# A change to a kernel

A Trainium2 kernel in raw Bass. Each change is traced through the code before it is run; then its result is given, and at the end why.

## The inputs

The reference program's inputs, by name, type and shape:

~~~text
x: float32 [3125, 128]
src: int32 [103125]
dst: int32 [103125]
edge_attr_64: float32 [103125, 64]
L0_gnn_W1: float32 [128, 128]
L0_gnn_b1: float32 [128]
L0_gnn_W2: float32 [128, 128]
L0_gnn_b2: float32 [128]
L1_gnn_W_in: float32 [128, 128]
L1_gnn_b_in: float32 [128]
L1_gnn_W_out: float32 [128, 128]
L1_gnn_b_out: float32 [128]
L1_gnn_w_ih: float32 [384, 256]
L1_gnn_w_hh: float32 [384, 128]
L1_gnn_b_ih: float32 [384]
L1_gnn_b_hh: float32 [384]
L2_gnn_u: float32 [64, 64]
L2_gnn_w1: float32 [256, 256]
L2_gnn_b1: float32 [256]
L2_gnn_w2: float32 [256, 256]
L2_gnn_b2: float32 [256]
L2_gnn_w3: float32 [256, 128]
L2_gnn_b3: float32 [128]
L3_gnn_Ws0: float32 [128, 256]
L3_gnn_Wn0: float32 [128, 256]
L3_gnn_b0: float32 [256]
L3_gnn_Ws1: float32 [256, 128]
L3_gnn_Wn1: float32 [256, 128]
L3_gnn_b1: float32 [128]
~~~

## The kernel

This version passes the check below. Parts that the changes do not touch are left out, as marked.

~~~python
from contextlib import ExitStack
import concourse.bass as bass
from concourse import mybir
F32 = mybir.dt.float32
F32R = mybir.dt.float32r
BF16 = mybir.dt.bfloat16
FP16 = mybir.dt.float16
U8 = mybir.dt.uint8
I32 = mybir.dt.int32
ALU = mybir.AluOpType
ACT = mybir.ActivationFunctionType
AX = mybir.AxisListType
N = 3125
E = 103125
D = 128
DE = 64
LO, HI = 125, 25
# ... lines 18 to 37 left out
CH = 392
NC = 8
NP = CH * NC
# ... lines 41 to 50 left out
def gnn_program(nc, x, src, dst, edge_attr, p, out):
    with ExitStack() as ctx:
        def sb(name, shape, dt):
            return ctx.enter_context(nc.sbuf_tensor(name, shape, dt))
        def sem(name):
            return ctx.enter_context(nc.semaphore(name))
        counts = sb("counts", [LO, HI, NP], U8)
        xT = sb("xT", [D, NP], F32)
        eaT = sb("eaT", [D, NP], F32)
        rowb = sb("rowb", [D, NP], F32)
        wa = sb("wa", [D, HI * D], F32)
        wb = sb("wb", [D, HI * D], F32)
        f_hi_all = sb("f_hi", [D, HI, D], F32R)
        f_lo_all = sb("f_lo", [D, HI, D], F32R)
        stage_all = sb("stage", [D, 2 * NP], F32R)
        f_hi, f_lo, stage = f_hi_all[:LO, :, :], f_lo_all[:LO, :, :], stage_all[:LO, :]
        ident = sb("ident", [128, 128], F32)
# ... lines 68 to 74 stand in the diff
        tmp = sb("tmp", [D, 4, CH], F32)
        dis_col = sb("dis_col", [LO, HI], F32)
        in_inv = sb("in_inv", [LO, HI], F32)
        small = sb("small", [D, 16], F32)
        ones_bf = small[:, 11:12].bitcast(BF16)[:, 0:1]
        g_rows_r = sb("g_rows_r", [LO, 2 * D], F32R)[:, :]
        dis_tmp = tmp[:LO, 3, 0:HI]
        dis_rest = tmp[:LO, 3, 32:32 + HI]
        dis_part = tmp[:LO, 3, 64:64 + 3 * HI].bitcast(BF16)[:, 0:3 * HI].rearrange("p (k h) -> p k h", k=3)
        tmp_row = tmp[:LO, :, :].rearrange("p a b -> p (a b)")
        unlike_junk = tmp_row[:, 0:500].bitcast(U8)
        unlike = tmp_row[:, 600:640]
        corner = tmp_row[:, 640:640 + LO]
        bank = [ctx.enter_context(nc.psum_tensor(f"bank{i}", [128, 512], F32)) for i in range(8)]
# ... lines 89 to 92 left out
        before = free[:, 0:GP * NS * 2].bitcast(BF16).rearrange("p (g b) -> p g b", g=GP)
# ... lines 94 to 101 left out
        lists_i = wa[:LO, 0:NQ * 2 * SLOTS].bitcast(I32)
# ... lines 103 to 112 left out
        xT_bf = xT[:, :].bitcast(BF16)
        rowb_bf = rowb[:, :].bitcast(BF16)
        tmp_f = tmp[:, :, :].rearrange("p a b -> p (a b)")
# ... lines 116 to 123 left out
        def carve(n):
            at[0] += n
            return xT[:, at[0] - n:at[0]]
# ... lines 127 to 135 left out
        w_order = [f"wih{i}" for i in range(6)] + [f"whh{i}" for i in range(3)]
        wt = {n: wl1[:, (i + 3) * D:(i + 4) * D] for i, n in enumerate(w_order)}
        gate_w = wl1[:, 3 * D:9 * D]
        gate_pairs = gate_w.rearrange("p (g k n) -> p g k n", g=3, k=2)
        wt["L0_gnn_W1"], wt["L0_gnn_W2"] = wl3[:, 0:D], wl3[:, D:2 * D]
# ... lines 141 to 149 left out
        BIAS_AT, PARTS = 96, 3
        bias_rows = slice(BIAS_AT, BIAS_AT + 2 * PARTS)
        bias_f = wb[bias_rows, 17 * D:20 * D]
        bias_part = wb[bias_rows, 14 * D:17 * D].bitcast(BF16)[:, 0:3 * D]
        bias_bf = wl1[bias_rows, 0:3 * D].bitcast(BF16)[:, 0:3 * D]
        has_edges = eaT[bias_rows, :].bitcast(BF16)[:, 0:NP]
        edge_rows = eaT[bias_rows, :].bitcast(BF16)[:, NP:2 * NP]
        raw = wb[:, 0:11 * D].rearrange("p (w n) -> p w n", w=11)
# ... lines 158 to 163 stand in the diff
        g_rows = tmp[:LO, 0, 0:2 * D]
        g_idx = small[:LO, 12:13].bitcast(I32)
        g_key_i = small[:LO, 13:14].bitcast(I32)
        g_key = small[:LO, 14:15]
        g_bad = small[:, 6:7]
        g_most = small[:, 8:9]
# ... lines 170 to 173 left out
        s = {n: sem(n) for n in (
            "edges_in x_in w_in const_made last_made starts_made idx_made pool_w dve_w act_w "
            "slots_clean list_made list_t list_kept lo_hot key_hot dst_hot unit_made unit_kept ea_made ea_kept deg_in deg_out "
            "dis_split raw_in raw_t raw_kept xt_made xt_kept f_hi_made f_lo_made nodes_made set_d_ready set_d_used set_a_ready "
            "set_a_used sum_kept fm_done fm_kept fm_more pre_made gate_h norm_t norm_var norm_sd norm_scale norm_za norm_zd "
# ... lines 179 to 185 stand in the diff
        g_rounded = {k: sem(f"g_rounded{k}") for k in (1, 2, 3, 5, 6, 7)}
        g_rows_in = {k: sem(f"g_rows_in{k}") for k in (0, 1, 2, 3, 5, 6, 7)}
        out_done = [sem(f"out_done{b}") for b in range(3)]
        list_in = [sem(f"list_in{q}") for q in range(NQ)]
# ... lines 190 to 193 left out
        class Count:
            def __init__(self):
                self.n = 0
            def next(self):
                self.n += 1
                return self.n
# ... lines 200 to 205 left out
        def chunk(c):
            return slice(c * CH, (c + 1) * CH) if isinstance(c, int) else bass.ds(c * CH, CH)
# ... lines 208 to 314 left out
        def flag_of(eng):
            eng.wait_ge(s["flag_made"], 2)
# ... lines 317 to 398 left out
        def _(sp):
            def degrees_to_tiles(landed):
                for r in range(2):
                    sp.dma_start(dis_col[:, r:HI - 1:2], deg_d[0:PAIRED].rearrange("(h l r) -> r l h", l=LO, r=2)[r]).then_inc(landed, 16)
                sp.dma_start(dis_col[:, HI - 1:HI], deg_d[PAIRED:N].rearrange("(l a) -> l a", a=1)).then_inc(landed, 16)
# ... lines 404 to 407 left out
            for e in range(NE):
# ... lines 409 to 416 left out
                if e >= X_FROM and (e - X_FROM) % X_EVERY == 0 and (e - X_FROM) // X_EVERY <= PAIRS:
                    h = (e - X_FROM) // X_EVERY * 2
                    a, n = h * LO, min(2, HI - h)
                    sp.dma_start(wa[:LO, h * D:(h + n) * D], x[a:a + n * LO, :].rearrange("(p r) f -> p (r f)", r=n)).then_inc(s["x_in"], 16)
# ... lines 421 to 424 left out
            for r in range(2):
                sp.dma_start(dis_col[:, r:HI - 1:2], deg_d[0:PAIRED].rearrange("(h l r) -> r l h", l=LO, r=2)[r]).then_inc(s["deg_in"], 16)
# ... lines 427 to 435 left out
            sp.dma_start(dis_col[:, HI - 1:HI], deg_d[PAIRED:N].rearrange("(l a) -> l a", a=1)).then_inc(s["deg_in"], 16)
# ... lines 437 to 443 left out
            sp.wait_ge(s["fold_kept"], 2)
# ... lines 445 to 450 left out
            sp.wait_ge(s["gates_done"], 4 * NC - 2)
# ... lines 452 to 468 left out
        def _(pool):
# ... lines 470 to 479 left out
            nc.gpsimd.memset(cols[:, C_EPS:C_EPS + 1], EPS).then_inc(s["const_made"], 1)
# ... lines 481 to 498 left out
            pool.wait_ge(s["flag_part"], 1)
# ... lines 500 to 520 left out
        def _(act):
            def col_load(c, ap, n):
                act.dma_start(cols[0:ap.shape[0] // n, c:c + n], ap.rearrange("(k p) -> p k", k=n)).then_inc(s["w_in"], 16)
# ... lines 524 to 536 left out
            act.dma_start(cols[0:DE, C_U:C_U + 1], p["L2_gnn_u"][0:1, :].rearrange("a f -> f a")).then_inc(s["w_in"], 16)
            col_load(C_BIN, p["L1_gnn_b_in"], 1)
            col_load(C_BOUT, p["L1_gnn_b_out"], 1)
            act.dma_start(wt["L0_gnn_W1"], p["L0_gnn_W1"]).then_inc(s["w_in"], 16)
            act.dma_start(wt["L0_gnn_W2"], p["L0_gnn_W2"]).then_inc(s["w_in"], 16)
            act.wait_ge(s["const_made"], 7)
            nc.scalar.activation(small[:, 10:11], mean_w[:, :], ACT.Copy).then_inc(s["act_w"], 1)
            def keep_lists(q):
                for k, kept in enumerate((lo_list, key_list)):
                    act.wait_ge(s["list_t"], 2 * q + 2)
                    nc.scalar.activation(kept[:, q * QL:(q + 1) * QL, :],
                                         bank[7][:, :].bitcast(BF16)[:, k * 256:(k + 1) * 256].rearrange("p (j c) -> p c j", j=2)[:, 0:QL, :],
                                         ACT.Copy).then_inc(s["list_kept"], 1)
# ... lines 550 to 559 left out
            for g in range(NGP):
                for u, (ug, i, n) in enumerate(UNITS):
# ... lines 562 to 565 left out
                    nc.scalar.activation(counts[:, :, d0:d0 + n * BW],
                                         bank[u % UB][:LO, 0:n * BK].rearrange("p (d h) -> p h d", h=HI), ACT.Copy).then_inc(s["unit_kept"], 1)
# ... lines 568 to 571 left out
                nc.scalar.activation(eaT[0:DE + 1, 2 * g * EW:(2 * g + ne) * EW], bank[5 + g % 2][0:DE + 1, 0:ne * EW], ACT.Copy).then_inc(s["ea_kept"], 1)
# ... lines 573 to 575 left out
            for i, (g, n) in enumerate(GROUPS):
                act.wait_ge(s["xt_made"], i + 1)
                nc.scalar.activation(at_nodes(xT[:, g * LO:(g + n) * LO], n), by_node(bank[4 + i % 4][:, 0:n * LO], n), ACT.Copy).then_inc(s["xt_kept"], 1)
# ... lines 579 to 581 left out
            for g in range(3):
                n = 4 if g < 2 else 1
                act.wait_ge(s["raw_t"], g + 1)
                nc.scalar.activation(wl1[:, (3 + 4 * g) * D:(3 + 4 * g + n) * D], bank[g][:, 0:n * D], ACT.Copy).then_inc(s["raw_kept"], 1)
            xn = wa[:LO, :].rearrange("p (h f) -> p h f", h=HI)
            for i, (g, n) in enumerate(GROUPS):
                act.wait_ge(s["nodes_made"], i + 1)
                nc.scalar.activation(f_hi[:, g:g + n, :], xn[:, g:g + n, :], ACT.Copy).then_inc(s["f_hi_made"], 1)
            def keep_row(i):
                for k, (g, n) in enumerate(GROUPS):
                    act.wait_ge(s["row_made"], NGR * i + k + 1)
                    nc.scalar.activation(at_nodes(rowb[:, g * LO:(g + n) * LO], n), by_node(bank[4 + k % 4][:, 0:n * LO], n), ACT.Copy).then_inc(s["row_kept"], 1)
            act.wait_ge(s["fold_made"], 3)
            nc.scalar.activation(bias_f, bank[2][bias_rows, 0:3 * D], ACT.Copy).then_inc(s["bias_kept"], 1)
            for k, (g, n) in enumerate(((0, 4), (4, 2))):
                nc.scalar.activation(wl1[:, (3 + g) * D:(3 + g + n) * D], bank[k][:, 0:n * D], ACT.Copy).then_inc(s["fold_kept"], 1)
            keep_row(0)
            def widen_set(q, pair, h, u):
                c = pair * 2 + h
                m = h * 2 + u // 2
                act.wait_ge(s["set_a_used"], pair * 4 + (16 * q + m + 1))
                nc.scalar.activation(set_buffer(u, m), counts[:, SETS[u][0]:sum(SETS[u]), chunk(c)], ACT.Copy).then_inc(s["set_a_ready"], 1)
            def rest_of_sum(q, done=()):
# ... lines 605 to 609 left out
            def upper_halves(i):
                for k, (g, n) in enumerate(GROUPS):
                    act.wait_ge(s["nodes_made"], (1, 2)[i == 4] * NGR + k + 1)
                    nc.scalar.activation(f_hi[:, g:g + n, :], bank[4 + k % 4][:LO, 0:n * D].rearrange("p (h f) -> p h f", h=n),
                                         ACT.Copy).then_inc(s["f_hi_made"], 1)
            def deviations(i, part):
                n = n_place(i, part)
                act.wait_ge(s["norm_var"], parts_until(i, part))
                nc.scalar.activation(n["sd"], n["var"], ACT.Sqrt, bias=cols[:LO, C_EPS:C_EPS + 1], scale=1.0 / D).then_inc(s["norm_sd"], 1)
            def scaled(i, k):
# ... lines 620 to 625 left out
                for h in range(n):
                    last = nc.scalar.activation(z_group(i, k)[:, h, :], bank[NORM_BANK[i][k]][:LO, h * D:(h + 1) * D], ACT.Identity,
                                                scale=p["scale"][:, o + h:o + h + 1], bias=p["shift"][:, o + h:o + h + 1])
                last.then_inc(s["norm_za"], 1)
            def keep_back(i, k):
                g, n = GROUPS[k]
                act.wait_ge(s["norm_back"], NGR * i + k + 1)
                nc.scalar.activation(at_nodes(xT[:, g * LO:(g + n) * LO], n), by_node(bank[BACK_BANK[i][k]][:, 0:n * LO], n), ACT.Copy).then_inc(s["xt_a"], 1)
            def high_part(i, k):
                g, n = GROUPS[k]
                wait_scaled(act, i, k)
                nc.scalar.activation(f_hi[:, g:g + n, :], z_group(i, k), ACT.Copy).then_inc(s["f_hi_made"], 1)
            act.wait_ge(s["w_in"], 14 * 16)
            rest_of_sum(0)
            for c in range(NC):
                act.wait_ge(s["fm_done"], c + 1)
                nc.scalar.activation(wa[:, chunk(c)], bank[c % 2][:, 0:CH], ACT.Relu, bias=cols[:, C_B1:C_B1 + 1]).then_inc(s["fm_kept"], 1)
# ... lines 643 to 654 left out
            with act.If(taken):
                act.wait_ge(s["g_redo"], R_TILES + 4)
                nc.scalar.activation(n_whole("sd")[:, 0:20], n_whole("var")[:, 0:20], ACT.Sqrt, bias=cols[:LO, C_EPS:C_EPS + 1], scale=1.0 / D).then_inc(s["g_redo"], 1)
# ... lines 658 to 678 left out
            for c in range(NC):
                act.wait_ge(s["gates_done"], 4 * c + 1)
                if c >= 1:
                    act.wait_ge(s["gate_y"], c)
                nc.scalar.activation(tmp[:, 0, :], bank[0][:, 0:CH], ACT.Sigmoid, bias=cols[:, C_BR:C_BR + 1]).then_inc(s["gate_r"], 1)
                act.wait_ge(s["gates_done"], 4 * c + 2)
                nc.scalar.activation(tmp[:, 1, :], bank[1][:, 0:CH], ACT.Sigmoid, bias=cols[:, C_BZ:C_BZ + 1]).then_inc(s["gate_z"], 1)
                if c == 6:
                    scaled(1, 0)
                    scaled(1, 1)
                if c == 7:
# ... lines 690 to 696 stand in the diff
            def hidden(st, c):
                act.wait_ge(s["l2_h2" if st else "l2_h1"], c + 1)
                if c >= 2:
                    act.wait_ge(s["l2_y" if st else "l2_h2"], c - 1)
                bcol = C_L2B2 if st else C_L2BU
                for m in range(2):
                    last = nc.scalar.activation(l2_hidden(st, c, m), bank[2 * st + m][:, 0:CH], ACT.Identity, bias=cols[:, bcol + m:bcol + m + 1])
                last.then_inc(s["l2_b2" if st else "l2_b1"], 1)
            act.wait_ge(s["bu_made"], 1)
# ... lines 706 to 737 left out
            for c in range(NC):
                act.wait_ge(s["l3_h"], c + 1)
                for m in range(2):
                    last = nc.scalar.activation((wb, eaT)[m][:, chunk(c)], bank[2 * (c % 2) + m][:, 0:CH], ACT.Relu,
                                                bias=cols[:, C_L3B0 + m:C_L3B0 + m + 1])
# ... lines 743 to 758 left out
            with act.If(taken):
                act.wait_ge(s["g_redo"], R_NODES + 4)
                nc.scalar.activation(n_whole("sd"), n_whole("var"), ACT.Sqrt, bias=cols[:LO, C_EPS:C_EPS + 1], scale=1.0 / D).then_inc(s["g_redo"], 1)
        @block.vector
        def _(dve):
            landed = Count()
# ... lines 765 to 769 left out
            def compare(q0, q1):
                for g in range(GP):
                    nc.vector.tensor_scalar(before[:, g, q0:q1], block_no[:, q0:q1], last_dst[:, g:g + 1], None, ALU.is_gt).then_inc(s["before_made"], 1)
            def list_starts(q):
# ... lines 774 to 776 left out
                dve.wait_ge(s["dve_w"], landed.next())
                nc.vector.tensor_scalar(list_idx[:QL, q:q + 1], first_edge[:, q:q + 1], float(E - SLOTS), None, ALU.min).then_inc(s["idx_made"], 1)
            def edge_starts(b):
                q0, q1 = INDEX_BANKS[b]
                e0, e1 = q0 // BW, -(-q1 // BW)
                nc.vector.tensor_scalar(starts_f[:, e0:e1], bank[b][0:1, 0:q1 - q0:BW], float(GE), float(E - ECAP), ALU.mult, ALU.min).then_inc(s["dve_w"], 1)
                nc.vector.tensor_scalar(ends_f[:, e0:e1], bank[b][0:1, 0:q1 - q0:BW], 1.0, float(NG), ALU.add, ALU.min).then_inc(s["dve_w"], 1)
                dve.wait_ge(s["dve_w"], landed.next())
                nc.vector.tensor_copy(starts_i[:, e0:e1], starts_f[:, e0:e1]).then_inc(s["starts_made"], 1)
                landed.next()
            def make_lists(q):
# ... lines 788 to 790 left out
                nc.vector.tensor_scalar(half_i, l_src, -0.5, 0.5, ALU.add, ALU.mult).then_inc(s["dve_w"], 1)
                nc.vector.tensor_scalar(hi_i, l_src, 0.5 - LO, 0.5 / LO, ALU.add, ALU.mult).then_inc(s["dve_w"], 1)
                nc.vector.tensor_scalar(dst_25, l_dst, float(HI), key_base[:LO, q:q + 1], ALU.mult, ALU.add).then_inc(s["dve_w"], 1)
                for _ in range(3):
                    landed.next()
                dve.wait_ge(s["dve_w"], landed.n)
                nc.vector.scalar_tensor_tensor(half_i, l_src, -float(PAIRED // 2), half_i, ALU.add, ALU.max).then_inc(s["dve_w"], 1)
                nc.vector.scalar_tensor_tensor(dst_25, hi_i, 2.0, dst_25, ALU.mult, ALU.add).then_inc(s["dve_w"], 1)
# ... lines 799 to 802 left out
                dve.wait_ge(s["dve_w"], landed.n)
                nc.vector.scalar_tensor_tensor(src_odd, half_i, -2.0, l_src, ALU.mult, ALU.add).then_inc(s["dve_w"], 1)
                nc.vector.scalar_tensor_tensor(list_bf[:, q % 2, 0, :], hi_i, -float(LO), half_i, ALU.mult, ALU.add).then_inc(s["list_made"], 1)
                dve.wait_ge(s["dve_w"], landed.next())
# ... lines 807 to 814 left out
            nc.vector.tensor_tensor(unsorted, dst_i, dst_next, ALU.is_gt).then_inc(s["dve_w"], 1)
            dve.wait_ge(s["dve_w"], landed.n + 1)
            nc.vector.tensor_reduce(g_bad[:LO, :], unsorted, AX.X, ALU.max).then_inc(s["dve_w"], 1)
# ... lines 818 to 825 left out
            dve.wait_ge(s["dve_w"], landed.n)
            nc.vector.scalar_tensor_tensor(spans[:, 1:NE + 1], ends_f[:, 1:NE + 1], float(GE), starts_f[:, 0:NE], ALU.mult, ALU.subtract).then_inc(s["dve_w"], 1)
            dve.wait_ge(s["dve_w"], landed.next())
            nc.vector.tensor_reduce(g_most[0:1, :], spans[:, 1:NE + 1], AX.X, ALU.max).then_inc(s["dve_w"], 1)
# ... lines 830 to 832 left out
            dve.wait_ge(s["dve_w"], landed.n)
            nc.vector.scalar_tensor_tensor(g_bad[0:1, :], g_most[0:1, :], float(ECAP), g_bad[0:1, :], ALU.is_gt, ALU.max).then_inc(s["dve_w"], 1)
            landed.next()
            for g in range(NGP):
# ... lines 837 to 849 left out
                if g == NQ:
                    nc.vector.tensor_tensor(crowded[:QL, :], lists_i.rearrange("p (q s) -> p q s", q=NQ)[:, :, SLOTS - 1], past_block[:QL, :],
                                            ALU.is_lt).then_inc(s["dve_w"], 1)
                    dve.wait_ge(s["dve_w"], landed.next())
                    nc.vector.scalar_tensor_tensor(crowded[:QL, :], list_idx[:QL, :], float(E - SLOTS), crowded[:QL, :], ALU.is_ge, ALU.is_lt).then_inc(s["dve_w"], 1)
                    dve.wait_ge(s["dve_w"], landed.next())
                    nc.vector.tensor_reduce(g_most[:LO, :], crowded[:QL, :], AX.X, ALU.max).then_inc(s["dve_w"], 1)
                    dve.wait_ge(s["dve_w"], landed.next())
                    nc.vector.tensor_tensor(g_bad[:LO, :], g_bad[:LO, :], g_most[:LO, :], ALU.max).then_inc(s["flag_part"], 1)
# ... lines 859 to 871 left out
            nc.vector.memset(rowb[:, N:NP], 0.0).then_inc(s["pads_made"], 1)
            nc.vector.memset(xT[:, N:NP], 0.0).then_inc(s["pads_made"], 1)
            dve.wait_ge(s["deg_in"], 48)
            nc.vector.tensor_reduce(g_most[:LO, :], dis_col[:, :], AX.X, ALU.max).then_inc(s["dve_w"], 1)
            dve.wait_ge(s["dve_w"], landed.next())
            nc.vector.tensor_scalar(g_most[:LO, :], g_most[:LO, :], 120.0, None, ALU.is_gt).then_inc(s["dve_w"], 1)
            dve.wait_ge(s["dve_w"], landed.next())
            nc.vector.tensor_tensor(g_any[:LO, :], g_most[:LO, :], g_bad[:LO, :], ALU.max).then_inc(s["flag_part"], 1)
            dve.wait_ge(s["flag_made"], 1)
            nc.vector.tensor_scalar(g_flag, bank[3][0:1, 0:1], 0.0, None, ALU.is_gt).then_inc(s["flag_made"], 1)
            taken = flag_of(dve)
            general_one_hots(dve, 0, taken, lambda c: nc.vector.tensor_copy(eaT[0:DE + 1, chunk(c)], bank[c][0:DE + 1, 0:CH]))
            with dve.If(taken):
                dve.wait_ge(s["deg_again"], 64)
            nc.vector.tensor_scalar(in_inv[:, :], dis_col[:, :], 1.0, None, ALU.max).then_inc(s["dve_w"], 1)
            dve.wait_ge(s["dve_w"], landed.next())
            nc.vector.reciprocal(in_inv[:, :], in_inv[:, :]).then_inc(s["in_ready"], 1)
            nc.vector.tensor_scalar(dis_col[:, :], dis_col[:, :], 1.0, None, ALU.min).then_inc(s["dve_w"], 1)
            dve.wait_ge(s["dve_w"], landed.next())
            dve.wait_ge(s["sqrt_made"], 1)
            nc.vector.tensor_tensor(dis_col[:, :], dis_col[:, :], dis_tmp[:, :], ALU.mult).then_inc(s["dis_ready"], 1)
            dve.wait_ge(s["dis_ready"], 1)
            xn = wa[:LO, :].rearrange("p (h f) -> p h f", h=HI)
            dve.wait_ge(s["xt_kept"], NGR)
            for i, (g, n) in enumerate(GROUPS):
                nc.vector.tensor_tensor(xn[:, g:g + n, :], xn[:, g:g + n, :],
                                        dis_col[:, g:g + n].rearrange("p (h a) -> p h a", a=1).to_broadcast([LO, n, D]),
                                        ALU.mult).then_inc(s["nodes_made"], 1)
            def conv(q, pair, off, u):
                m = off * 3 + u // 2
                dve.wait_ge(s["set_d_used"], pair * 6 + (24 * q + m + 1))
                nc.vector.tensor_copy(set_buffer(u, m), counts[:, SETS[u][0]:sum(SETS[u]), chunk(pair * 2 + off)]).then_inc(s["set_d_ready"], 1)
# ... lines 904 to 906 left out
            nc.vector.tensor_copy(dis_part[:, 0, :], dis_col[:, :]).then_inc(s["dis_split"], 1)
            dve.wait_ge(s["dis_split"], 1)
            nc.vector.tensor_tensor(dis_rest, dis_col[:, :], dis_part[:, 0, :], ALU.subtract).then_inc(s["dis_split"], 1)
# ... lines 910 to 919 left out
                                        ALU.subtract).then_inc(s["f_lo_made"], 1)
            dve.wait_ge(s["const_made"], 7)
            for m, a in ((C_MIN, BIAS_AT), (C_MOUT, BIAS_AT + PARTS)):
                nc.vector.tensor_reduce(cols[:, m:m + 1], ident[:, a:a + PARTS], AX.X, ALU.add)
# ... lines 924 to 929 stand in the diff
                nc.vector.tensor_copy(bias_part, bias_f).then_inc(s["bias_split"], 1)
                dve.wait_ge(s["bias_split"], 1 if m is mid else 3)
                nc.vector.scalar_tensor_tensor(bias_f if m is mid else bias_bf, bias_part, m, bias_f, ALU.mult, ALU.subtract).then_inc(s["bias_split"], 1)
                dve.wait_ge(s["bias_split"], 2 if m is mid else 4)
            def neighbour_sum(q, dest, more=None, then=None, unrolled=False, first_last=True, squared=False, early=None):
                def keep(pair, off):
                    c = pair * 2 + off
                    if squared:
                        nc.vector.tensor_tensor(rowb[:, chunk(c)], rowb[:, chunk(c)], rowb[:, chunk(c)], ALU.mult).then_inc(s["rowb_sq"], 1)
                        dve.wait_ge(s["rowb_sq"], c + 1)
                    dve.wait_ge(s["set_d_used"], pair * 6 + (24 * q + 3 * off + 3 + 2))
                    kept = dest(c) if callable(dest) else dest[:, chunk(c)]
                    nc.vector.tensor_tensor(kept, bank[off][:, 0:CH], rowb[:, chunk(c)], ALU.mult).then_inc(s["sum_kept"], 1)
# ... lines 943 to 971 left out
            def statistics(i, k):
# ... lines 973 to 979 left out
                landed.next()
            def variances(i, part):
                n = n_place(i, part)
                even, odd = n["stats"][:, :, 1], n["stats"][:, :, 4]
                dve.wait_ge(s["dve_w"], landed.n)
# ... lines 985 to 987 left out
                dve.wait_ge(s["dve_w"], landed.next())
                nc.vector.tensor_tensor(n["gap"], n["gap"], n["gap"], ALU.mult).then_inc(s["dve_w"], 1)
                dve.wait_ge(s["dve_w"], landed.next())
                nc.vector.scalar_tensor_tensor(n["var"], n["gap"], D / 4.0, n["var"], ALU.mult, ALU.add).then_inc(s["norm_var"], 1)
            def scales(i, part):
# ... lines 993 to 995 left out
                dve.wait_ge(s["dve_w"], landed.next())
# ... lines 997 to 1008 left out
            def keep_back(i, k):
                g, n = GROUPS[k]
                dve.wait_ge(s["norm_back"], NGR * i + k + 1)
                nc.vector.tensor_copy(at_nodes(xT[:, g * LO:(g + n) * LO], n), by_node(bank[BACK_BANK[i][k]][:, 0:n * LO], n)).then_inc(s["xt_d"], 1)
# ... lines 1013 to 1016 left out
            def sum_times_factor(k, dest):
                general_one_hots(dve, k, taken,
                                 lambda c: nc.vector.tensor_tensor(dest[:, chunk(c)], bank[c][:, 0:CH], rowb[:, chunk(c)], ALU.mult))
            dve.wait_ge(s["row_kept"], NGR)
            dve.wait_ge(s["pads_made"], 2)
            def compared(j):
# ... lines 1023 to 1028 left out
                if g is not None:
                    own = counts[:, 2 * h:2 * h + 2, 2 * LO * g + r:2 * LO * (g + n):2].rearrange("p q (g l) -> p g l q", l=LO)
                    nc.vector.scalar_tensor_tensor(junk.rearrange("p (g l q) -> p g l q", g=n, q=2), turned, 0.0, own, ALU.add, ALU.not_equal,
                                                   accum_out=unlike[:, j:j + 1]).then_inc(s["unlike_made"], 1)
                else:
                    for q in range(2):
                        own = counts[:, 2 * h + q:2 * (h + n):2, PAIRED:N]
                        last = nc.vector.scalar_tensor_tensor(junk[:, q * n * LO:(q + 1) * n * LO].rearrange("p (g l) -> p g l", g=n), turned[:, :, :, q], 0.0, own,
                                                              ALU.add, ALU.not_equal, accum_out=unlike[:, j + 2 * q:j + 2 * q + 1])
                    last.then_inc(s["unlike_made"], 1)
            def look(q, c):
                for j in looks(q, c):
                    compared(j)
                if (q, c) == (0, 0):
                    dve.wait_ge(s["corner_made"], 2)
# ... lines 1044 to 1049 stand in the diff
                nc.vector.tensor_tensor(g_odd[:LO, :], g_odd[:LO, :], g_any[:LO, :], ALU.max).then_inc(s["odd_made"], 1)
                dve.wait_ge(s["flag_odd"], 1)
                nc.vector.tensor_scalar(g_flag_odd, bank[2][0:1, 0:1], 0.0, None, ALU.is_gt).then_inc(s["flag_odd"], 1)
            nc.vector.memset(unlike, 0.0).then_inc(s["dve_w"], 1)
            landed.next()
            nc.vector.tensor_copy(corner, counts[:, HI - 1, PAIRED:N]).then_inc(s["corner_made"], 1)
            dve.wait_ge(s["dve_w"], landed.n)
            neighbour_sum(0, wb, unrolled=True, early=lambda c: look(0, c))
            sum_times_factor(1, wb)
            for c in range(NC):
                dve.wait_ge(s["fm_kept"], c + 1)
                nc.vector.tensor_tensor(wa[:, chunk(c)], wa[:, chunk(c)], rowb[:, chunk(c)], ALU.mult).then_inc(s["fm_more"], 1)
            first_sets(1)
            lower_halves(1)
            def with_input(c):
                return nc.vector.scalar_tensor_tensor(wa[:, chunk(c)], wb[:, chunk(c)], cols[:, C_B2:C_B2 + 1], xT[:, chunk(c)], ALU.add, ALU.add)
            def general_with_input(c):
                nc.vector.tensor_tensor(wb[:, chunk(c)], bank[c][:, 0:CH], rowb[:, chunk(c)], ALU.mult).then_inc(s["g_redo"], 1)
                dve.wait_ge(s["g_redo"], c + 1)
                return with_input(c)
            def first_norm(c):
# ... lines 1071 to 1077 left out
                if c == 7:
                    variances(0, 1)
                    scales(0, 1)
                look(1, c)
# ... lines 1082 to 1089 stand in the diff
            general_one_hots(dve, 2, taken, general_with_input)
            with dve.If(taken):
                nc.vector.tensor_copy(set_buffer(0, 0), counts[:, SETS[0][0]:sum(SETS[0]), chunk(0)]).then_inc(s["g_redo"], 1)
                dve.wait_ge(s["g_redo"], R_TILES)
                wait_scaled(dve, 0, 3)
                all_stats = tmp[:LO, 3, 0:6 * 20].rearrange("p (h s) -> p h s", s=6)
# ... lines 1096 to 1133 left out
            low_part(0, 2, 6)
            def back_in_sum(c):
                if c in (2, 4, 6):
                    keep_back(0, c - 1)
                look(2, c)
# ... lines 1139 to 1144 stand in the diff
            odd_kind = flag_of_odd(dve)
            general_one_hots(dve, 4, odd_kind, lambda c: nc.vector.tensor_copy(wb[:, chunk(c)], bank[c][:, 0:CH]))
            with dve.If(odd_kind):
                nc.vector.tensor_scalar(edge_rows, rowb[bias_rows, :], cols[bias_rows, C_MIN:C_MIN + 1], None, ALU.mult).then_inc(s["odd_w"], 1)
                dve.wait_ge(s["odd_w"], 1)
                nc.vector.scalar_tensor_tensor(edge_rows, wb[bias_rows, 0:NP], cols[bias_rows, C_MOUT:C_MOUT + 1], edge_rows, ALU.mult, ALU.add).then_inc(s["odd_w"], 1)
                dve.wait_ge(s["odd_w"], 2)
                nc.vector.tensor_scalar(wb[:, 0:NP], wb[:, 0:NP], 1.0, None, ALU.max).then_inc(s["odd_w"], 1)
# ... lines 1153 to 1159 stand in the diff
            for c in range(NC):
                dve.wait_ge(s["gates_done"], 4 * c + 3)
                dve.wait_ge(s["gate_r"], c + 1)
                nc.vector.scalar_tensor_tensor(tmp[:, 2, :], bank[3][:, 0:CH], cols[:, C_BHH + 2:C_BHH + 3], tmp[:, 0, :], ALU.add, ALU.mult).then_inc(s["gate_h"], 1)
                if c in (3, 4, 5):
                    statistics(1, c - 3)
                if c == 5:
                    variances(1, 0)
                    dve.wait_ge(s["l2_bias"], 1)
                    nc.vector.tensor_tensor(cols[:, C_L2BU:C_L2BU + 2], cols[:, C_L2B1:C_L2B1 + 2], bank[7][:, 0:2], ALU.add).then_inc(s["bu_made"], 1)
# ... lines 1170 to 1173 left out
                dve.wait_ge(s["gates_done"], 4 * c + 4)
                dve.wait_ge(s["gate_h"], c + 1)
                nc.vector.tensor_tensor(tmp[:, 2, :], tmp[:, 2, :], bank[2][:, 0:CH], ALU.add).then_inc(s["gate_t"], 1)
                dve.wait_ge(s["gate_n"], c + 1)
                dve.wait_ge(s["gate_z"], c + 1)
                nc.vector.tensor_tensor(tmp[:, 0, :], xT[:, chunk(c)], tmp[:, 3, :], ALU.subtract).then_inc(s["dve_w"], 1)
                dve.wait_ge(s["dve_w"], landed.next())
                nc.vector.tensor_tensor(tmp[:, 0, :], tmp[:, 0, :], tmp[:, 1, :], ALU.mult).then_inc(s["dve_w"], 1)
                dve.wait_ge(s["dve_w"], landed.next())
                nc.vector.tensor_tensor(tmp[:, 0, :], tmp[:, 0, :], tmp[:, 3, :], ALU.add).then_inc(s["dve_w"], 1)
                dve.wait_ge(s["dve_w"], landed.next())
                nc.vector.tensor_tensor(wa[:, chunk(c)], tmp[:, 0, :], xT[:, chunk(c)], ALU.add).then_inc(s["gate_y"], 1)
# ... lines 1186 to 1248 left out
            def general_with_state(c):
                nc.vector.tensor_tensor(wa[:, chunk(c)], bank[c][:, 0:CH], rowb[:, chunk(c)], ALU.mult).then_inc(s["g_redo"], 1)
# ... lines 1251 to 1267 left out
            def result(c):
                nc.vector.tensor_tensor(wa[:, chunk(c)], wa[:, chunk(c)], tmp[:, 1 + c % 2, :], ALU.add).then_inc(s["y_made"], 1)
# ... lines 1270 to 1276 left out
            with dve.If(taken):
                for c in range(NC):
                    dve.wait_ge(s["g_redo"], R_SUMS + NC)
                    nc.vector.scalar_tensor_tensor(wa[:, chunk(c)], bank[c][:, 0:CH], cols[:, C_L3B1:C_L3B1 + 1], wa[:, chunk(c)], ALU.add, ALU.add).then_inc(s["g_redo"], 1)
# ... lines 1281 to 1306 left out
        def _(pe):
            mm = nc.tensor.matmul
# ... lines 1309 to 1311 left out
            for b, (q0, q1) in enumerate(INDEX_BANKS):
                for g in range(GP):
                    pe.wait_ge(s["before_made"], GP * b + g + 1)
                    last = mm(bank[b][:, 0:q1 - q0], ones_bf[:LO, :].to_broadcast([LO, D]), before[:, g, q0:q1], start=g == 0, stop=g == GP - 1)
# ... lines 1316 to 1327 left out
            for g in range(NGP):
# ... lines 1329 to 1331 left out
                for u, (ug, i, n) in enumerate(UNITS):
# ... lines 1333 to 1336 left out
                    for b in range(n):
                        for j in range(2):
                            last = mm(bank[u % UB][:, b * BK:(b + 1) * BK], oh_lo[r][:, i + b, :, j], oh_key[r][:, i + b, :, j], start=(j == 0), stop=(j == 1))
# ... lines 1340 to 1345 left out
                for k, e in enumerate(edge_blocks(g)):
                    pe.wait_ge(ea_ready[e % RE], 16 * (e // RE + 1))
                    for j in range(TE):
                        last = mm(bank[5 + r][0:DE + 1, k * EW:(k + 1) * EW], ea_in[e % RE][:, j, 0:DE + 1], oh_dst[r][:, k * TE + j, :], start=(j == 0), stop=(j == TE - 1))
# ... lines 1350 to 1355 left out
            xn = wa[:LO, :].rearrange("p (h f) -> p h f", h=HI)
# ... lines 1357 to 1362 left out
            pe.wait_ge(s["flag_part"], 2)
            mm(bank[3][0:1, 0:1], g_any[:LO, :], mean_w[:LO, 0:1], start=True, stop=True).then_inc(s["flag_made"], 1)
# ... lines 1365 to 1367 left out
            for g in range(3):
                n = 4 if g < 2 else 1
                for i in range(n):
                    last = nc.tensor.transpose(bank[g][:, i * D:(i + 1) * D], raw[:, 2 + 4 * g + i, :], ident[:, :])
# ... lines 1372 to 1377 stand in the diff
                    last.then_inc(s["fold_made"], 1)
            for g in range(3):
                for k in range(2):
                    last = mm(bank[2][:, g * D:(g + 1) * D], bias_w[:, k, :], wt[f"wih{2 * g + k}"], start=(k == 0), stop=(k == 1))
            last.then_inc(s["fold_made"], 1)
            def sum_chunk(q, t, h, between=None, looking=False):
                for u, (first, n) in enumerate(SETS):
# ... lines 1385 to 1403 left out
                    for k in range(n):
                        mm(bank[h][:, 0:CH], f_hi[:, first + k, :], rhs[:, k, :], start=(first + k == 0), stop=False)
                        last = mm(bank[h][:, 0:CH], f_lo[:, first + k, :], rhs[:, k, :], start=False, stop=(first + k == HI - 1))
# ... lines 1407 to 1454 left out
            def back_group(i, k):
                g, n = GROUPS[k]
                wait_scaled(pe, i, k)
                if i == 1 and k == 0:
                    pe.wait_ge(s["bu_made"], 1)
# ... lines 1460 to 1477 left out
            for c in range(NC):
# ... lines 1479 to 1483 left out
                mm(bank[c % 2][:, 0:CH], wt["L0_gnn_W1"], wb[:, chunk(c)], start=True, stop=True).then_inc(s["fm_done"], 1)
            node_tiles(1, lambda o, n: mm(o, wa[:, n], wt["L0_gnn_W2"], start=True, stop=True), "fm_more")
# ... lines 1486 to 1506 left out
            for c in range(NC):
                if c == NC - 1:
                    pe.wait_ge(s["odd_made"], 1)
                    mm(bank[2][0:1, 0:1], g_odd[:LO, :], mean_w[:LO, 0:1], start=True, stop=True).then_inc(s["flag_odd"], 1)
                sum_chunk(2, c // 2, c % 2, back_in_sum, looking=True)
# ... lines 1512 to 1523 stand in the diff
                        pe.wait_ge(s["gate_r"], c)
                    input_gates(c, 0, two_sums)
                    if c:
                        pe.wait_ge(s["gate_z"], c)
                    input_gates(c, 1, two_sums)
                    if c:
                        pe.wait_ge(s["gate_h"], c)
                    mm(bank[3][:, 0:CH], wt["whh2"], xT[:, chunk(c)], start=True, stop=True).then_inc(s["gates_done"], 1)
                    if c:
                        pe.wait_ge(s["gate_t"], c)
                    input_gates(c, 2, two_sums)
# ... lines 1535 to 1537 left out
                    if c == 4:
                        pe.wait_ge(s["l2w_in"], 64)
                        for m in range(2):
                            last = mm(bank[7][:, m:m + 1], l2w1u[:, m * D:(m + 1) * D], cols[0:DE, C_U:C_U + 1], start=True, stop=True)
                        last.then_inc(s["l2_bias"], 1)
# ... lines 1543 to 1549 stand in the diff
            with pe.If(odd_kind):
                inputs_there()
                for k in ODD:
                    general_products(pe, k, None, [])
# ... lines 1554 to 1558 left out
            def hidden1(c):
                if c >= 1:
                    pe.wait_ge(s["l2_b1"], c)
                wait_back(pe, 1, ((c + 1) * CH - 1) // (4 * LO))
                for m in range(2):
                    mm(bank[m][:, 0:CH], l2w1x[:, m * D:(m + 1) * D], xT[:, chunk(c)], start=True, stop=False)
                    last = mm(bank[m][:, 0:CH], l2w1a[:, m * D:(m + 1) * D], eaT[0:DE, chunk(c)], start=False, stop=True)
                last.then_inc(s["l2_h1"], 1)
            def hidden2(c):
                pe.wait_ge(s["l2_a1"], c + 1)
                if c >= 1:
                    pe.wait_ge(s["l2_b2"], c)
                else:
                    pe.wait_ge(s["l2w_in"], 80)
                for m in range(2):
                    for k in range(2):
                        last = mm(bank[2 + m][:, 0:CH], l2w2[:, k, m * D:(m + 1) * D], l2_hidden(0, c, k), start=(k == 0), stop=(k == 1))
                last.then_inc(s["l2_h2"], 1)
            def result(c):
# ... lines 1578 to 1580 left out
                for k in range(2):
                    last = mm(bank[4][:, 0:CH], l2w3[:, k, :], l2_hidden(1, c, k), start=(k == 0), stop=(k == 1))
# ... lines 1583 to 1675 left out
~~~

## The check

Each version is built for the chip and then run in the instruction-level simulator with its race detector on. The run must end, and the outputs must be finite and agree with the reference within bounds. A version can fail by a data race, a semaphore race, a deadlock, NaN or inf, wrong values, a read of memory that it has not written, or a refusal by the build. The simulator fills memory that was never written with NaN and refuses most reads of bytes that still belong to an earlier tile.

## Change 1, to the kernel above

~~~diff
--- before.py
+++ after.py
@@ -68,7 +68,7 @@
         ident_bf = sb("ident_bf", [128, 128], BF16)
         ident_h = sb("ident_h", [128, 128], FP16)
         mean_w = sb("mean_w", [D, 1], F32)
-        cols = sb("cols", [D, 28], F32)
+        cols = sb("cols", [D, 32], F32)
         wl1 = sb("wl1", [D, 12 * D], F32)
         wl3 = sb("wl3", [D, 8 * D], F32)
         n_small = wl1[:LO, 192:336]
@@ -158,6 +158,7 @@
         C_B1, C_B2, C_BIH, C_BHH, C_L2B1, C_L2B2, C_L2B3, C_L3B0, C_L3B1, C_U, C_L2BU = \
             0, 1, 2, 5, 8, 10, 12, 13, 15, 16, 17
         C_BR, C_BZ, C_EPS = 19, 20, 21
+        C_BN, C_BF, FOLD_AT = 28, 29, 400
         C_BIN, C_BOUT, C_MIN, C_MOUT, C_MID, C_LOW = 22, 23, 24, 25, 26, 27
         one_hot = stage[:, 0:NP]
         node_no = stage[:, NP:2 * NP]
@@ -179,7 +180,7 @@
             "norm_back xt_a xt_d g_redo row_made row_kept dis_ready in_ready pads_made y_made "
             "unlike_t unlike_made corner_made odd_made flag_odd odd_w ws_out ws_made ws_again gates_done gate_r gate_z gate_t gate_n gate_y "
             "l2w_in l2_bias l2_h1 l2_a1 l2_h2 l2_a2 l2_y l3_h l3_hk l3_y pad_made l3w_in rowb_sq bias_w_made bias_kept "
-            "bias_split fold_made fold_kept masks_made ind_made l2_b1 l2_b2 bu_made flag_part flag_made "
+            "bias_split fold_made fold_kept masks_made l2_b1 l2_b2 bu_made flag_part flag_made "
             "g_table_made g_key_made g_hot g_used g_kept o_table_made o_key_made o_hot o_used o_kept deg_again g_idx_seen before_made before_summed next_in sqrt_made"
         ).split()}
         g_loaded = [sem(f"g_loaded{k}") for k in range(8)]
@@ -690,7 +691,7 @@
                     scaled(1, 2)
                     keep_back(1, 0)
                 act.wait_ge(s["gate_t"], c + 1)
-                nc.scalar.activation(tmp[:, 3, :], tmp[:, 2, :], ACT.Tanh, bias=cols[:, C_BIH + 2:C_BIH + 3]).then_inc(s["gate_n"], 1)
+                nc.scalar.activation(tmp[:, 3, :], tmp[:, 2, :], ACT.Tanh, bias=cols[:, C_BN:C_BN + 1]).then_inc(s["gate_n"], 1)
                 if c == 5:
                     deviations(1, 0)
             nc.scalar.activation(small[:, 0:1], mean_w[:, :], ACT.Sqrt)
@@ -924,6 +925,8 @@
             nc.vector.tensor_reduce(cols[:, C_MID:C_MID + 1], ident[:, BIAS_AT:BIAS_AT + 2 * PARTS].rearrange("p (k n) -> p k n", k=2)[:, :, 1:3], AX.XY, ALU.add)
             nc.vector.tensor_reduce(cols[:, C_LOW:C_LOW + 1], ident[:, BIAS_AT + 2:BIAS_AT + 2 * PARTS:PARTS], AX.X, ALU.add).then_inc(s["masks_made"], 1)
             dve.wait_ge(s["bias_kept"], 1)
+            nc.vector.tensor_copy(cols[:, C_BF:C_BF + 3], bank[1][:, FOLD_AT:FOLD_AT + 3]).then_inc(s["dve_w"], 1)
+            landed.next()
             dve.wait_ge(s["masks_made"], 1)
             mid, low = cols[bias_rows, C_MID:C_MID + 1], cols[bias_rows, C_LOW:C_LOW + 1]
             for m in (mid, low):
@@ -1044,6 +1047,10 @@
                     nc.vector.scalar_tensor_tensor(corner, bank[4][:LO, 0:LO], 0.0, counts[:, HI - 1, PAIRED:N], ALU.add, ALU.not_equal,
                                                    accum_out=unlike[:, 39:40]).then_inc(s["corner_made"], 1)
             def all_looked():
+                nc.vector.tensor_reduce(g_most[:LO, :], dis_col[:, :], AX.X, ALU.min).then_inc(s["dve_w"], 1)
+                dve.wait_ge(s["dve_w"], landed.next())
+                nc.vector.tensor_scalar(unlike[:, 38:39], g_most[:LO, :], 0.0, None, ALU.is_le).then_inc(s["dve_w"], 1)
+                dve.wait_ge(s["dve_w"], landed.next())
                 dve.wait_ge(s["unlike_made"], len(ALIKE))
                 nc.vector.tensor_reduce(g_odd[:LO, :], unlike, AX.X, ALU.max).then_inc(s["dve_w"], 1)
                 dve.wait_ge(s["dve_w"], landed.next())
@@ -1082,8 +1089,6 @@
                 if c == 0:
                     dve.wait_ge(s["ws_out"], 16)
                     nc.vector.tensor_tensor(gate_pairs[:, :, 0, :], gate_pairs[:, :, 0, :], gate_pairs[:, :, 1, :], ALU.add).then_inc(s["ws_made"], 1)
-                if c == 1:
-                    nc.vector.tensor_scalar(has_edges, rowb[bias_rows, :], 0.0, None, ALU.is_gt).then_inc(s["ind_made"], 1)
             def input_added(c):
                 nc.vector.scalar_tensor_tensor(wa[:, chunk(c)], tmp[:, 2, :], cols[:, C_B2:C_B2 + 1], xT[:, chunk(c)], ALU.add, ALU.add).then_inc(s["y_made"], 1)
             neighbour_sum(1, lambda c: tmp[:, 2, :], input_added, 2, unrolled=True, early=first_norm)
@@ -1139,6 +1144,9 @@
                 if c == 6:
                     all_looked()
             nc.vector.tensor_tensor(cols[:, C_BR:C_BZ + 1], cols[:, C_BIH:C_BIH + 2], cols[:, C_BHH:C_BHH + 2], ALU.add).then_inc(s["dve_w"], 1)
+            nc.vector.tensor_tensor(cols[:, C_BN:C_BN + 1], cols[:, C_BIH + 2:C_BIH + 3], cols[:, C_BF + 2:C_BF + 3], ALU.add)
+            dve.wait_ge(s["dve_w"], landed.next())
+            nc.vector.tensor_tensor(cols[:, C_BR:C_BZ + 1], cols[:, C_BR:C_BZ + 1], cols[:, C_BF:C_BF + 2], ALU.add).then_inc(s["dve_w"], 1)
             dve.wait_ge(s["dve_w"], landed.next())
             neighbour_sum(2, wa, unrolled=True, first_last=False, squared=True, early=back_in_sum)
             sum_times_factor(3, wa)
@@ -1153,7 +1161,9 @@
                 dve.wait_ge(s["odd_w"], 3)
                 nc.vector.reciprocal(wb[:, 0:NP], wb[:, 0:NP]).then_inc(s["odd_w"], 1)
                 dve.wait_ge(s["odd_w"], 4)
-                nc.vector.tensor_scalar(has_edges, edge_rows, 0.0, None, ALU.is_gt).then_inc(s["odd_w"], 1)
+                nc.vector.tensor_scalar(has_edges, edge_rows, 0.0, None, ALU.is_gt)
+                nc.vector.tensor_copy(cols[:, C_BN:C_BN + 1], cols[:, C_BIH + 2:C_BIH + 3])
+                nc.vector.tensor_tensor(cols[:, C_BR:C_BZ + 1], cols[:, C_BIH:C_BIH + 2], cols[:, C_BHH:C_BHH + 2], ALU.add).then_inc(s["odd_w"], 1)
                 dve.wait_ge(s["odd_w"], 5)
             general_one_hots(dve, 5, odd_kind,
                              lambda c: nc.vector.tensor_tensor(wb[:, chunk(c)], bank[c][:, 0:CH], wb[:, chunk(c)], ALU.mult))
@@ -1372,6 +1382,9 @@
                 last.then_inc(s["raw_t"], 1)
             pe.wait_ge(s["raw_kept"], 3)
             pe.wait_ge(s["bias_w_made"], 1)
+            for g in range(3):
+                for k in range(2):
+                    mm(bank[1][:, FOLD_AT + g:FOLD_AT + g + 1], wt[f"wih{2 * g + k}"], cols[:, C_BIN + k:C_BIN + k + 1], start=(k == 0), stop=(k == 1))
             for i in range(6):
                 last = mm(bank[i // 4][:, i % 4 * D:(i % 4 + 1) * D], raw[:, i % 2, :], wt[f"wih{i}"], start=True, stop=True)
                 if i in (3, 5):
@@ -1512,12 +1525,14 @@
             general_products(pe, 3, taken, [("sum_kept", 3 * NC), ("xt_a", 4), ("xt_d", 3)])
             odd_kind = flag_of_odd(pe)
             def input_gates(c, g, two_sums):
-                mm(bank[g][:, 0:CH], wt[f"wih{2 * g}"], wa[:, chunk(c)], start=True, stop=False)
+                last = mm(bank[g][:, 0:CH], wt[f"wih{2 * g}"], wa[:, chunk(c)], start=True, stop=not two_sums and g == 2)
                 if two_sums:
                     mm(bank[g][:, 0:CH], wt[f"wih{2 * g + 1}"], wb[:, chunk(c)], start=False, stop=False)
                 if g < 2:
-                    mm(bank[g][:, 0:CH], wt[f"whh{g}"], xT[:, chunk(c)], start=False, stop=False)
-                mm(bank[g][:, 0:CH], bias_bf[:, g * D:(g + 1) * D], has_edges[:, chunk(c)], start=False, stop=True).then_inc(s["gates_done"], 1)
+                    last = mm(bank[g][:, 0:CH], wt[f"whh{g}"], xT[:, chunk(c)], start=False, stop=not two_sums)
+                if two_sums:
+                    last = mm(bank[g][:, 0:CH], bias_bf[:, g * D:(g + 1) * D], has_edges[:, chunk(c)], start=False, stop=True)
+                last.then_inc(s["gates_done"], 1)
             def gates(two_sums):
                 for c in range(NC):
                     if c:
@@ -1543,7 +1558,6 @@
                     if c in (6, 7):
                         back_group(1, c - 6)
             def inputs_there():
-                pe.wait_ge(s["ind_made"], 1)
                 pe.wait_ge(s["ws_made"], 1)
                 pe.wait_ge(s["sum_kept"], 3 * NC)
                 wait_back_all(pe, 0)
~~~

### Trace

1. The diff in order.
- `cols` grows from 28 to 32 fp32 columns. `C_BN`=28, `C_BF`=29, `FOLD_AT`=400.
- Semaphore `ind_made` is dropped.
- The ACT Tanh bias moves from `C_BIH + 2` to `C_BN`.
- DVE copies `bank[1][:, 400:403]` into `cols[:, 29:32]` after `bias_kept`, with a `dve_w` increment.
- `all_looked` adds a min over `dis_col` into `g_most`, then a test into `unlike[:, 38:39]`.
- `first_norm` loses the `has_edges` write.
- `C_BN`, `C_BR` and `C_BZ` gain the folded bias.
- The odd branch restores the unfolded biases.
- PE adds six one-column matmuls into bank 1.
- `input_gates` keeps the bias matmul only for `two_sums`.
- `inputs_there` loses one wait.

2. Space. In bytes per partition: counts 78400; xT, eaT and rowb 37632; wa and wb 25600; f_hi and f_lo 25600; stage 25088; identities 1024; mean_w 4; wl1 and wl3 10240; tmp 6272; cols 112 becoming 128; dis_col and in_inv 200; small 64; g_rows_r 1024. The total is about 211276 against the Trainium skill's roughly 208 KiB usable (SBUF page). Growth is 16 bytes and about 1.5 KB remains. Any tensors in left-out lines are not shown. Columns 28 to 31 are in bounds and clash with no named column, since the old highest is 27.

3. PE fold matmuls. Could they read weights not yet there? `pe.wait_ge(s["raw_kept"], 3)` closes the `wih` copies. `cols[:, 22:24]` is loaded by ACT DMAs on `w_in`. The preceding `bias_w_made` wait is the only visible candidate, and the producer of `bias_w` is left out. The result `wih.T @ b` is the same product as `bias_w.T @ wih` in bank 2.

4. Accumulation bits in bank 1. For g=0: start at column 400, then stop. For g=1: column 401, whose start clears the bank's bits. For g=2: column 402. Each group is complete before the next start, and i=4, 5 later start at columns 0 and 128. The PSUM page says a start clears bits and not data, so columns 400:403 survive. ACT overwrites `wl1` only after `fold_made` reaches 3, and PE matmuls complete in order, so the old `wih` values are read in time.

5. DVE copy of bank 1: who else is in that bank? ACT runs:
`act.wait_ge(s["fold_made"], 3)`
`activation(bias_f, bank[2]...)...then_inc(s["bias_kept"], 1)`
then, with no wait, k=0 reads `bank[0][:, 0:512]` and k=1 reads `bank[1][:, 0:256]`, incrementing `fold_kept`. DVE runs `dve.wait_ge(s["bias_kept"], 1)` and then `tensor_copy(cols[:, C_BF:C_BF + 3], bank[1][:, FOLD_AT:FOLD_AT + 3])`. `bias_kept`=1 arrives before ACT's k=1 read. DVE waits on no `fold_kept`, and ACT's k=1 waits on nothing from DVE. The columns are disjoint, but both reads cover 128 partitions of bank 1.

6. Can the two reads meet in time? If DVE sits at `bias_kept`, its short copy fits inside ACT's bank 0 copy of 512 columns. If DVE arrives late, after its last `f_lo` subtraction and the four mask reductions, it can land on ACT's read of bank 1. The PSUM page states that ScalarE-read with VectorE-read on one bank and quadrant raises the collision, at disjoint columns too. No printed line orders this pair.

7. PE's next write of bank 1 against the DVE copy: `sum_chunk` with h=1 needs the DVE set m=3. `neighbour_sum(0, ...)` comes after `dve.wait_ge(s["dve_w"], landed.n)`, whose count includes the copy. That closes this pair.

8. Counts of `dve_w`. The copy increments and `landed.next()` follows. `all_looked` gains two increments and two waits. The bias lines have two increments, with an unsignalled C_BN add between them, and two waits. C_BN's write precedes the second increment on the same engine, and Tanh waits on `gate_t`, later still. The counts agree.

9. `all_looked`. `dis_col` is min(degree, 1) times a factor, so it is 0 exactly where the degree is 0. Its last write was waited on through `dis_ready`. `unlike[:, 38:39]` lies inside the memset range. Whether `ALIKE` uses column 38 is left out. With every value positive, both `has_edges` rows would be 1, so a constant bias equals the old term.

10. `input_gates` without two sums. g=0, 1: `wih` start, `whh` stop, increment. g=2: one matmul with start and stop, increment. Four `gates_done` increments per chunk remain, with `whh2`. With two sums the bias matmul closes the group as before.

11. Odd branch. `has_edges`, C_BN and C_BR are written, and the last instruction raises `odd_w` to 5, matching the wait. The biases return to unfolded values, so the bias is not counted twice. `general_one_hots(5)` follows on DVE ahead of PE's gates.

12. The removed `ind_made` wait also ordered `bias_bf` for PE. `sum_kept` at 3·8=24 comes from later DVE work, so that ordering holds. `has_edges` has no reader on the one-sum path.

13. Forecast. The arithmetic, counts and branches hold. The one open place is step 5: ACT and DVE both read bank 1 after `bias_kept` with nothing between them, a bank conflict by the PSUM page. It depends on timing and on read pairs being judged as conflicts, so the forecast leans to B with a large chance of a pass.

Verdict before the run: it fails with a data race (chance of passing: 50 in 100).

### Result

The version failed with a data race.

~~~text
PsumBankConflict: PSUM bank conflict (core 0): DVE READ(bank1) and the earlier Activation READ(bank1) both use PSUM bank 1, partitions 0-31, and nothing orders them: the earlier instruction is Activation instruction #364 and engine DVE is only synchronized with Activation instructions through #362.
Prior Instruction I-2615 : ACT Activation out=[dt.float32@wl1_set+896:[[1536, 128], [1, 256]]] in=[dt.float32@bank1_set:[[512, 128], [1, 256]], 0, 1, 0] func=ActivationFunctionType.Copy  update:S[fold_kept]++1
Current Instruction I-3944 : DVE TensorCopy wait:S[bias_kept]>=1 out=[dt.float32@cols_set+29:[[32, 128], [1, 3]]] in=[dt.float32@bank1_set+400:[[512, 128], [1, 3]]]  update:S[dve_w]++1
~~~

## Trying a fix

Step 5 found this. DVE's copy of `bank[1][:, 400:403]` waits only for `bias_kept`, Activation #362; #364 is the k=1 `fold_kept` read of columns 0 to 255. The copy must wait for `fold_kept` at 2, raised by that read.

~~~diff
--- before.py
+++ after.py
@@ -926,4 +926,5 @@
             nc.vector.tensor_reduce(cols[:, C_LOW:C_LOW + 1], ident[:, BIAS_AT + 2:BIAS_AT + 2 * PARTS:PARTS], AX.X, ALU.add).then_inc(s["masks_made"], 1)
             dve.wait_ge(s["bias_kept"], 1)
+            dve.wait_ge(s["fold_kept"], 2)
             nc.vector.tensor_copy(cols[:, C_BF:C_BF + 3], bank[1][:, FOLD_AT:FOLD_AT + 3]).then_inc(s["dve_w"], 1)
             landed.next()
~~~

The count 2 arrives only when ACT's read of bank 1 is complete, so the pair is ordered. ACT waits for nothing from DVE between `bias_kept` and that read, so no cycle arises. No count or space changes. What remains is a fault that this one hid, most likely around column 38 of `unlike`, whose users are partly left out, or in the new bias values. A pass is likely. Chance of passing: 87 in 100.

The patched version passed the check.

The run confirms that waiting for `fold_kept` at 2 is enough for the check; the patched version was not run on a chip. It cures the fault: ACT's read must finish first. The change is kept whole. What is given up is DVE's freedom to start this copy and the bias split after it during ACT's two fold copies. The forecast's doubt over column 38 of `unlike` brought no failure in this run.

## Why change 1 failed

The deciding rule, stated by the Trainium skill's PSUM page and applied by the check, is bank and partitions, reads included. Before the change `bias_f` was the only result of these ACT copies that DVE read here, which `bias_kept` covers, and DVE had no read of bank 1 at this point.

A chip would be harmed if the reads overlap: that page measures ScalarE-read against VectorE-read on one bank and quadrant as `PSUM_COLLISION`, with mostly wrong data. Whether they would overlap on a chip was not run.

The trace in hindsight. Steps 5 and 6 decided it. The result settles step 13's doubt, "read pairs being judged as conflicts": they are, and the message rests on missing order, so step 6's timing did not have to be known. Step 7 leans on left-out lines: those after `conv` do not show whether the m=3 set is made before the copy. Step 3 takes the contents of `bias_w` and the order of the `cols` loads from left-out lines, and step 9 leaves `ALIKE` unseen; the patched version passed with all three unchanged. Step 9 also speaks of both `has_edges` rows, but `bias_rows` covers six, three for each bias. Its claim that a constant bias equals the old term holds for the columns of the N nodes only: `rowb[:, N:NP]` is set to 0.0, so the old term was 0 in those 11 padding columns and the new bias is added there too. Step 2's sum recounts to 211276 bytes.

To carry over. When a change adds a read of a PSUM bank, list every other engine's reads as well as writes of that bank in the same 32-partition quadrants, and check that each is ordered against the new read: either the new read waits for a semaphore raised when that access is complete, or that access waits for the new read. Disjoint columns do not separate two engines.
